# A change to a kernel

A Trainium2 kernel in raw Bass. Each change is traced through the code before it is run; then its result is given, and at the end why.

## The inputs

The reference program's inputs, by name, type and shape:

~~~text
x: float32 [6250, 32]
src: int32 [106250]
dst: int32 [106250]
edge_attr_3: float32 [106250, 3]
L0_gnn_g: float32 [32, 192]
L0_gnn_mu: float32 [6, 3]
L0_gnn_sigma: float32 [6, 3]
L0_gnn_root: float32 [32, 32]
L0_gnn_bias: float32 [32]
L1_gnn_W1_l: float32 [32, 64]
L1_gnn_b1: float32 [64]
L1_gnn_W1_r: float32 [32, 64]
L1_gnn_W2_l: float32 [64, 32]
L1_gnn_b2: float32 [32]
L1_gnn_W2_r: float32 [64, 32]
L2_gnn_stn1_w: float32 [125, 1, 64]
L2_gnn_stn1_b: float32 [64]
L2_gnn_stn2_w: float32 [125, 64, 64]
L2_gnn_stn2_b: float32 [64]
L2_gnn_stn3_w: float32 [64, 64]
L2_gnn_stn3_b: float32 [64]
L2_gnn_stn4_w: float32 [64, 3]
L2_gnn_stn4_b: float32 [3]
L2_gnn_conv_w: float32 [125, 32, 32]
L2_gnn_conv_b: float32 [32]
L3_gnn_W_l_in: float32 [64, 32]
L3_gnn_b_l_in: float32 [64]
L3_gnn_W_r_in: float32 [64, 32]
L3_gnn_W_l_out: float32 [32, 64]
L3_gnn_b_l_out: float32 [32]
L3_gnn_W_r_out: float32 [32, 64]
~~~

## The kernel

This version passes the check below. Parts that the changes do not touch are left out, as marked.

~~~python
from contextlib import ExitStack
import numpy as np
import concourse.bass as bass
from concourse import mybir
F32 = mybir.dt.float32
I32 = mybir.dt.int32
I16 = mybir.dt.int16
BF16 = mybir.dt.bfloat16
F16 = mybir.dt.float16
ALU = mybir.AluOpType
ACT = mybir.ActivationFunctionType
AX = mybir.AxisListType
ENG = mybir.EngineType
ds = bass.ds
P = 128
N = 6250
E = 106250
# ... lines 18 to 28 left out
G = 4
R = 4
STEP = G * R
TILES_N = -(-((E + NB * (P - 1)) // P) // STEP) * STEP
UB = 10
TURN = UB * G
NT = TILES_N // TURN
RUN = 8
PAYW = RUN // 2 + 1
QUADS = P // RUN
TILES_D = -(-((E + (RUN - 1) * NB * NB + NB * (P - RUN)) // P + 1) // STEP) * STEP
UBD = 6
NTD = -(-((E + (RUN - 1) * NB * NB + NB * (P - RUN)) // P + 1) // (UBD * G))
assert NTD * UBD * G <= TILES_D
DSETS = TILES_D * QUADS // P
SSETS = -(-(((E + (RUN - 1) * NB * NB) // RUN + NB * (P - 1)) // P + 1) // 16) * 16
# ... lines 45 to 47 left out
TILES_C = -(-((E + CELLS * (P - 1)) // P) // STEP) * STEP
TD = TILES_D + STEP
TC = TILES_C + G
# ... lines 51 to 58 left out
KS, KD = 5, 3
# ... lines 60 to 62 left out
FAR = float(1 << 20)
RLOC, RSRC, RDLOC, RATT, RFRAC, RROWR, RROWC, RBLK, RW = 0, 1, 2, 3, 6, 9, 10, 11, 12
MSRC, MLOC, MATT, MGAU, MFRAC, MROWR, MROWC, META = 0, 1, 2, 5, 11, 14, 15, 16
DREC = XW + META
# ... lines 67 to 71 left out
def build(nc, A, out, debug=None):
    ctx = ExitStack()
    with ctx:
        uniq = [0]
        def sb_in(c, name, shape, dt=F32):
            uniq[0] += 1
            return c.enter_context(nc.sbuf_tensor(f"{name}_{uniq[0]}", shape, dt))
        phase_sems = []
        def sem_in(c, name):
            uniq[0] += 1
            phase_sems.append(nc.alloc_semaphore(f"{name}_{uniq[0]}"))
            return phase_sems[-1]
# ... lines 84 to 87 left out
        def dram(name, shape, dt=F32):
            return nc.dram_tensor(name, shape, dt).ap()
        ps = ctx.enter_context(nc.psum_tensor("ps", [P, 8, 512], F32))
        rec_d = dram("rec_d", (P * TILES_D, DREC))
        rec_r = dram("rec_r", (P * TILES_N, RW))
        map_dram = {k: dram(f"map_{k}", (MAPLEN,), I32) for k in ("d", "da", "r", "ra", "s", "c1", "c2")}
        QW = C + 1 + 4
        run_rows = dram("run_rows", (P * TILES_D, RUNW // 2))
        loc_d = dram("loc_d", (P * TILES_D,), BF16)
        src_d = dram("src_d", (P * TILES_D,))
        run_ids = dram("run_ids", (P * SSETS, PAYW))
        loc_s = dram("loc_s", (SSETS * RUN * P,), BF16)
        F1, F2 = 64, 32
# ... lines 101 to 107 stand in the diff
        before = sb_in(ctx, "before", [P, P])
        ones = sb_in(ctx, "ones", [P, P])
        lane_c = sb_in(ctx, "lane_c", [P, 1])
        tau = sb_in(ctx, "tau", [P, MQ])
        rl = sb_in(ctx, "rl", [P, TILES_N + STEP, 1])
        delta = sb_in(ctx, "delta", [CELLS, CELLS])
        to_run = sb_in(ctx, "to_run", [P, SSETS], I32)
        maps = {k: sb_in(ctx, f"maps_{k}", [1, tiles], I32) for k, tiles in (
            ("d", TILES_D), ("da", TILES_D), ("r", TILES_N), ("ra", TILES_N), ("s", SSETS), ("c", TILES_C))}
        x_nm = sb_in(ctx, "x_nm", [P, NB, C])
        h1 = sb_in(ctx, "h1", [P, NB * 64])
        pad2, zpad = sb_in(ctx, "pad2", [P, 2, F2 + 4]), sb_in(ctx, "zpad", [P, 2 * (F1 + 1)])
        tick = nc.alloc_semaphore("tick")
        def bcast(ap, shape):
            return ap.to_broadcast(shape)
        def sort_bases(then, c, totals):
            tot_i, nt, st, endt = c["tot_i"], c["nt"], c["st"], c["endt"]
            bins = totals.shape[-1]
            then(nc.vector.tensor_scalar(tot_i[:, :], totals, float(P - 1), None, ALU.add))
# ... lines 127 to 131 left out
        def sort_map(then, c, tag, bins):
# ... lines 133 to 137 left out
            then(nc.vector.tensor_scalar(tb[:, :], tb[:, :], float(bins - 1), None, ALU.min))
# ... lines 139 to 170 left out
            then(nc.vector.tensor_reduce(c["first"][:, :], c["own"][:, :], AX.X, ALU.add))
            then(nc.vector.tensor_scalar(c["first"][:, :], c["first"][:, :], float(P), None, ALU.mult))
# ... lines 173 to 213 left out
            then(nc.vector.scalar_tensor_tensor(out=seen[:, :], in0=seen[:, :], scalar=c["first"][:, 0:1], in1=total[:, :],
                                                op0=ALU.add, op1=ALU.subtract))
# ... lines 216 to 308 left out
        def scatter_rings(c, words):
            return dict(idx=sb_in(c, "sc_idx", [EP, 2, GN], I32), rec=sb_in(c, "sc_rec", [EP, 2, GN, words]),
                        fed=sem_in(c, "fed"), sent=[sem_in(c, f"sent{n}") for n in range(2)])
        def scatter_feed(act, s, row, rec, i, first):
            for n in range(2):
                j = i * (2 * GN) + n * GN
                if not first:
                    act.wait_ge(s["sent"][n], 16 * GN * i)
                nc.scalar.copy(s["idx"][:, n, :], row[:, ds(j, GN)]).then_inc(s["fed"], 1)
                nc.scalar.copy(s["rec"][:, n, :, :], rec[:, ds(j, GN), :]).then_inc(s["fed"], 1)
        def scatter_pool(pool, s, table, rows):
            last_row = nc.gpsimd.to_reg(rows - 1)
            with pool.Fori(0, NTURN) as i:
                for n in range(2):
                    pool.wait_ge(s["fed"], 4 * i + 2 * n + 2)
                    nc.gpsimd.sem_inc(tick, 1)
                    for g in range(GN):
                        nc.gpsimd.indirect_dma_start(
                            out=table, out_offset=bass.IndirectOffsetOnAxis(ap=s["idx"][:, n, g:g + 1], axis=0),
                            in_=s["rec"][:, n, g, :], in_offset=None,
                            bounds_check=last_row, oob_is_err=False).then_inc(s["sent"][n], 16)
        def scatter_done(eng, s):
            for n in range(2):
                eng.wait_ge(s["sent"][n], 16 * GN * NTURN)
        def blank_tables(eng, sem, tables):
            parts, filled = 8, 0
            for table, pad, tiles in tables:
                groups = tiles // 2
                view = table.rearrange("(p t u) w -> p t (u w)", p=P, u=2)
                for q in range(parts):
                    t0, t1 = groups * q // parts, groups * (q + 1) // parts
                    eng.dma_start(view[:, t0:t1, :], bcast(pad.unsqueeze(1), [P, t1 - t0, pad.shape[1]])).then_inc(sem, 16)
# ... lines 341 to 348 left out
        pad1 = sb_in(nat, "pad1", [P, 2, F1 + 4])
        padd = sb_in(nat, "padd", [P, 4, DREC])
        padr = sb_in(nat, "padr", [P, TURN, RW])
        with ExitStack() as c:
# ... lines 353 to 365 left out
            s_src, s_dst, s_att, s_tables, s_out, s_blank, s_io, s_c, s_pads, s_x, s_fill, s_k = (sem_in(c, n) for n in (
                "src_loaded", "dst_loaded", "att_loaded", "tables", "filled", "edges_blanked", "iotas", "consts", "pads", "x_loaded", "prefilled", "chain"))
            with nc.Block() as block:
                @block.sync
                def _(sp):
                    def edges(to, what, p0, p1, cols, sem):
                        rows_in = what[p0 * EJ:p0 * EJ + (p1 - p0) * cols]
                        view = rows_in.rearrange("(p j) -> p j", j=cols) if len(what.shape) == 1 else \
                            rows_in.rearrange("(p j) d -> p j d", j=cols)
                        sp.dma_start(to[p0:p1, 0:cols], view).then_inc(sem, 16)
# ... lines 376 to 386 left out
                    sp.dma_start(mu_b[:, :], bcast(A["L0_gnn_mu"].rearrange("k d -> (k d)").unsqueeze(0),
                                                   [P, KG * KD])).then_inc(s_x, 16)
                    sp.dma_start(sg_b[:, :], bcast(A["L0_gnn_sigma"].rearrange("k d -> (k d)").unsqueeze(0),
                                                   [P, KG * KD])).then_inc(s_x, 16)
# ... lines 391 to 398 left out
                def _(act):
                    act.wait_ge(s_tables, 4)
                    act.wait_ge(s_att, 16 * len(PARTS))
                    parts, groups = 8, TILES_D // 4
                    view = rec_d.rearrange("(p t u) w -> p t (u w)", p=P, u=4)
                    pad = padd[:, :, :].rearrange("p u w -> p (u w)")
                    for q in range(parts):
                        t0, t1 = groups * q // parts, groups * (q + 1) // parts
                        nc.scalar.dma_start(view[:, t0:t1, :], bcast(pad.unsqueeze(1), [P, t1 - t0, 4 * DREC])).then_inc(s_out, 16)
                        act.wait_ge(s_out, 16 * (q + 1))
                @block.gpsimd
                def _(pool):
                    nc.gpsimd.iota(iota_i[:, :], [[1, P]], 0, 0).then_inc(s_io, 1)
                    nc.gpsimd.iota(lane_i[:, :], [[0, 1]], 0, 1).then_inc(s_io, 1)
                    nc.gpsimd.iota(tau_i[:, :], [[1, MQ]], 0, MQ).then_inc(s_io, 1)
# ... lines 414 to 418 left out
                def _(v):
# ... lines 420 to 428 left out
                    nc.vector.memset(padr[:, :, RROWR:RW], FAR).then_inc(s_pads, 1)
                    then(nc.vector.memset(padd[:, :, :], 0.0))
                    then(nc.vector.memset(pad1[:, :, :], 0.0))
                    then(nc.vector.memset(pad2[:, :, :], 0.0))
                    then(nc.vector.memset(zpad[:, :], 0.0))
                    then(nc.vector.memset(padd[:, :, XW + MSRC], float(NO_NODE)))
                    nc.vector.memset(padd[:, :, XW + MLOC], -1.0).then_inc(s_tables, 1)
                    nc.vector.memset(padd[:, :, XW + MROWR:DREC], FAR).then_inc(s_tables, 1)
                    nc.vector.memset(pad1[:, :, F1 + 3], FAR).then_inc(s_tables, 1)
                    nc.vector.memset(pad2[:, :, F2 + 3], FAR).then_inc(s_tables, 1)
                    v.wait_ge(s_io, 3)
                    then(nc.vector.tensor_copy(iota_f[:, :], iota_i[:, :]))
                    then(nc.vector.tensor_copy(lane_c[:, :], lane_i[:, :]))
                    then(nc.vector.tensor_copy(tau[:, :], tau_i[:, :]))
                    then(nc.vector.tensor_scalar(ident[:, :], iota_f[:, :], lane_c[:, 0:1], None, ALU.is_equal))
                    then(nc.vector.tensor_copy(ident_b[:, :], ident[:, :]))
                    then(nc.vector.tensor_scalar(before[:, :], iota_f[:, :], lane_c[:, 0:1], None, ALU.is_gt))
                    sort_consts(then, shared)
                    n_load = 16 * len(PARTS)
                    def keyed(node_i, word):
                        then(nc.vector.tensor_scalar(tmp_i[:, :], node_i[:, :], P - 1, None, ALU.bitwise_and))
# ... lines 450 to 455 left out
                    sort_dve(v, then, srt["r"], key_b[:, :], 50, NB, TILES_N, rec_n[:, :, RROWR], "r")
# ... lines 457 to 460 left out
                    then(nc.vector.tensor_copy(rec_n[:, :, RATT:RATT + KD], att[:, :, :]))
                    cells_dve(then, att[:, :, :], i0, rec_n[:, :, RFRAC:RFRAC + KD], key[:, :])
                    then(nc.vector.scalar_tensor_tensor(out=key_b[:, :], in0=rec_n[:, :, RROWR], scalar=-float(P * TILES_N), in1=key[:, :],
# ... lines 464 to 471 left out
        with ExitStack() as c:
# ... lines 473 to 482 left out
            with nc.Block() as block:
# ... lines 484 to 491 left out
                def _(pool):
                    scatter_pool(pool, rings, rec_r, P * TILES_N)
                @block.sync
                def _(sp):
                    sp.dma_start(g_sb[:, :], A["L0_gnn_g"]).then_inc(s_w, 16)
                    sp.dma_start(root[:, :], A["L0_gnn_root"]).then_inc(s_w, 16)
                    sp.dma_start(b_row[:, :], bcast(A["L0_gnn_bias"].unsqueeze(0), [P, C])).then_inc(s_w, 16)
                    blank_tables(sp, s_filled, ((cell1, pad1[:, :, :].rearrange("p u w -> p (u w)"), TC),
                                                (msg1, zpad[:, 0:2 * (F1 + 1)], TILES_N)))
                    sp.wait_ge(s_w, 48)
                    scatter_done(sp, rings)
                @block.tensor
                def _(pe):
                    pe.wait_ge(s_h, 1)
                    for ch in range(NCH):
                        if ch:
# ... lines 508 to 526 left out
                def _(v):
                    then = chain(v, s_k)
                    then(nc.vector.memset(rl[:, TILES_N:TILES_N + STEP, :], -1.0))
# ... lines 530 to 667 left out
                        nc.vector.tensor_scalar(corr[:, :], corr[:, :], w["first"][:, 0:1], None, ALU.add).then_inc(s_corr, 1)
# ... lines 669 to 671 left out
                        then(nc.vector.tensor_scalar(delta[:, :], w["first"][lanes, 0:1].to_broadcast([CELLS, CELLS]), -1.0 / RUN, None, ALU.mult))
# ... lines 673 to 684 left out
        def split_planes(then, to, rows, rest, t=None):
# ... lines 686 to 700 left out
        def layer_norm(hT, kept=None, planes=None):
            with ExitStack() as c:
# ... lines 703 to 709 left out
                with nc.Block() as block:
# ... lines 711 to 734 left out
                    def _(act):
# ... lines 736 to 740 left out
                        with act.Fori(0, NCH) as ch:
                            act.wait_ge(s_tr, ch + 1)
                            nc.scalar.sem_inc(tick, 1)
                            nc.scalar.copy(hs[:, :, :], h_nm[:, ds(ch * 7, 7), 0:C]).then_inc(s_hs, 1)
# ... lines 745 to 777 left out
        def send_runs(planes):
            W = RUNW
            RING = 4
            UNROLL = 16
            HU = UNROLL // 2
# ... lines 783 to 787 left out
            with ExitStack() as c:
                loc, hot = sb_in(c, "loc", [P, 2, HU, RUN * P], BF16), sb_in(c, "hot", [P, RING, RUN * P], BF16)
                rec, idx = sb_in(c, "rec", [P, UNROLL, RUN * W // 2]), sb_in(c, "idx", [P, 2, HU], I32)
                s_ld = [sem_in(c, f"loaded{u}") for u in range(2)]
                sent = [sem_in(c, f"sent{u}") for u in range(2)]
                s_hot, s_pick, s_fill, s_idx = (sem_in(c, n) for n in ("hot", "picked", "filled", "indexed"))
                with nc.Block() as block:
# ... lines 795 to 829 left out
                    def _(act):
                        def body(i, first):
                            for m in range(UNROLL):
                                k, u = i * UNROLL + m, m // HU
                                if m % HU == 0:
                                    if not first:
                                        act.wait_ge(sent[u], 16 * HU * i)
                                    nc.scalar.copy(idx[:, u, :], to_run[:, ds(i * UNROLL + m, HU)]).then_inc(s_idx, 1)
# ... lines 838 to 842 left out
                    def _(pool):
                        last_row = nc.gpsimd.to_reg(DSETS * P - 1)
                        with pool.Fori(0, TURNS) as i:
                            for m in range(UNROLL):
                                u = m // HU
                                if m % HU == 0:
                                    pool.wait_ge(s_idx, 2 * i + u + 1)
# ... lines 850 to 853 left out
                                nc.gpsimd.indirect_dma_start(
                                    out=out, out_offset=bass.IndirectOffsetOnAxis(ap=idx[:, u, m % HU:m % HU + 1], axis=0),
                                    in_=rec[:, m, :], in_offset=None,
                                    bounds_check=last_row, oob_is_err=False).then_inc(sent[u], 16)
                        for u in range(2):
                            pool.wait_ge(sent[u], 16 * HU * TURNS)
        def sum_runs(acc, planes=None):
            W = RUNW
            view = run_rows.rearrange("(t p) w -> p t w", p=P)
            sums = ps[:, 0:ABANKS, :].rearrange("p b n -> p (b n)")
            with ExitStack() as c:
# ... lines 865 to 880 left out
                with nc.Block() as block:
                    @block.sync
                    def _(sp):
                        with sp.Fori(0, NID) as i:
                            for n in range(R):
# ... lines 886 to 891 left out
                                sp.dma_start(got[:, n, :, :], view[:, ds(t, G), :]).then_inc(s_got[n], 16)
# ... lines 893 to 936 left out
                    def _(v):
                        def node(i, n):
# ... lines 939 to 941 left out
                            nc.vector.tensor_scalar(node_hot[:, n, :], loc[:, n, :], lane_c[:, 0:1], None, ALU.is_equal).then_inc(s_node, 1)
# ... lines 943 to 990 left out
        def job_send_ids(pay, idx, sent, blank, s_blank):
            def pool(eng):
                last_row = nc.gpsimd.to_reg(P * SSETS - 1)
                for b in range(DSETS):
                    nc.gpsimd.indirect_dma_start(
                        out=run_ids, out_offset=bass.IndirectOffsetOnAxis(ap=idx[:, b:b + 1], axis=0),
                        in_=pay[:, b, :], in_offset=None, bounds_check=last_row, oob_is_err=False).then_inc(sent, 16)
                eng.wait_ge(sent, 16 * DSETS)
            return dict(pool=pool, act=lambda eng: blank_tables(eng, s_blank, blank))
        def source_runs(pay, idx):
# ... lines 1001 to 1004 left out
            with ExitStack() as c:
# ... lines 1006 to 1020 left out
                with nc.Block() as block:
# ... lines 1022 to 1037 left out
                    def _(pool):
                        nc.gpsimd.iota(number[:, :], [[P, DSETS]], 0, 1).then_inc(s_num, 1)
# ... lines 1040 to 1068 left out
                    def _(v):
# ... lines 1070 to 1073 left out
                        nc.vector.memset(empty[:, :, PAYW - 1].bitcast(I32), 1 << 20).then_inc(s_empty, 2)
# ... lines 1075 to 1108 left out
        def turn_ids():
            FULL_Q = SSETS * RUN // P
            assert FULL_Q * P == SSETS * RUN and FULL_Q <= 16
            with ExitStack() as c:
# ... lines 1113 to 1115 left out
                s_io, s_loc, s_turned, s_kept, s_idx = (sem_in(c, n) for n in ("loaded", "loc", "turned", "kept", "to_run"))
                with nc.Block() as block:
# ... lines 1118 to 1124 left out
                    def _(v):
# ... lines 1126 to 1129 left out
                        nc.vector.tensor_copy(to_run[:, :], back[:, :, PAYW - 1].bitcast(I32)).then_inc(s_idx, 1)
                        v.wait_ge(s_turned, 1)
                        nc.vector.tensor_copy(by_set[:, :, :].rearrange("p q x -> p (q x)"), turned[:, 0:FULL_Q * P]).then_inc(s_kept, 1)
                        v.wait_ge(s_idx, 1)
# ... lines 1134 to 1164 left out
        def post_hidden(acc, h_nm, mean, wl, wr, b_in, vl, vr, b_out, planes, t_nm=None):
            H = 64
            with ExitStack() as c:
# ... lines 1168 to 1176 left out
                with nc.Block() as block:
# ... lines 1178 to 1216 left out
                    def _(act):
                        act.wait_ge(s_w, 16 * NW)
                        with act.Fori(0, NCH) as ch:
                            act.wait_ge(s_turn, ch + 1)
                            nc.scalar.sem_inc(tick, 1)
                            nc.scalar.copy(both_t[:, :], ps[0:2 * C, 0:2, :].rearrange("p b n -> p (b n)")[:, 0:CHUNK]).then_inc(s_copy, 1)
# ... lines 1223 to 1277 left out
        def elu_of(v, then, low, s_low, s_exp):
            def elu(e, x, view, b, to, sem):
                nc.vector.tensor_scalar(view(low[:, :]), x, b, 0.0, ALU.add, ALU.min).then_inc(s_low, 1)
# ... lines 1281 to 1285 left out
        def job_post_spline(c, acc, count_row, w1, b1, nodes, lent):
# ... lines 1287 to 1308 left out
            def act_chunk(act, ch):
# ... lines 1310 to 1314 left out
                nc.scalar.copy(nodes[:, ds(ch * 7 * H, 7 * H)], ps[:, 4, 0:7 * H]).then_inc(s_out, 1)
# ... lines 1316 to 1392 left out
        def source_order_pass(acc, w1, b1, nodes, row_d):
            RING = 5
            AHEAD = 3
            with ExitStack() as c:
# ... lines 1397 to 1404 left out
                idx, rec = sb_in(c, "idx", [P, UB, G], I32), sb_in(c, "rec", [P, UB, G, DREC])
# ... lines 1406 to 1408 left out
                sent = [sem_in(c, f"sent{n}") for n in range(UB)]
# ... lines 1410 to 1424 left out
                with nc.Block() as block:
                    @block.sync
                    def _(sp):
                        view = rec_r.rearrange("(p t) w -> p (t w)", p=P)
                        def load(i, u):
                            sp.dma_start(rrt[:, u, :, :].rearrange("p t w -> p (t w)"),
                                         view[:, ds(i * (TURN * RW), TURN * RW)]).then_inc(s_ld[u], 16)
# ... lines 1432 to 1440 left out
                    def _(act):
# ... lines 1442 to 1455 left out
                        def fill_meta(i, u):
# ... lines 1457 to 1460 left out
                            nc.scalar.copy(rl[:, ds(i * TURN, TURN), 0], rrt[:, u, :, RLOC]).then_inc(s_meta, 1)
                        def cast(k, m):
                            act.wait_ge(s_hot, k + 1)
                            act.wait_ge(s_turned, k + 1)
                            nc.scalar.copy(ohb[:, m % 2, :, :], oh[:, m % RING, :, :]).then_inc(s_cast, 1)
# ... lines 1466 to 1475 left out
                        def body(ip, first, last):
                            for u in range(2):
                                i = ip * 2 + u
                                more = not (last and u)
                                for n in range(UB):
# ... lines 1481 to 1496 left out
                                    if not (first and u == 0):
                                        act.wait_ge(sent[n], 16 * G * i)
# ... lines 1499 to 1518 left out
                    def _(pool):
                        last_row = nc.gpsimd.to_reg(P * TILES_D - 1)
                        with pool.Fori(0, NT) as i:
                            for n in range(UB):
                                pool.wait_ge(s_fill, i * UB + n + 3)
                                nc.gpsimd.sem_inc(tick, 1)
                                for g in range(G):
                                    nc.gpsimd.indirect_dma_start(
                                        out=rec_d, out_offset=bass.IndirectOffsetOnAxis(ap=idx[:, n, g:g + 1], axis=0),
                                        in_=rec[:, n, g, :], in_offset=None,
                                        bounds_check=last_row, oob_is_err=False).then_inc(sent[n], 16)
                        for n in range(UB):
                            pool.wait_ge(sent[n], 16 * G * NT)
# ... lines 1532 to 1665 left out
        def destination_order_pass(rd, acc, nodes, F, cells, load_weights):
            W = F + 4
            RING = UBD
            AHEAD = 3
            with ExitStack() as c:
# ... lines 1671 to 1675 left out
                idx, rec = sb_in(c, "idx", [P, UBD, G], I32), sb_in(c, "rec", [P, UBD, G, W])
# ... lines 1677 to 1680 left out
                sent = [sem_in(c, f"sent{n}") for n in range(UBD)]
                with nc.Block() as block:
                    @block.sync
                    def _(sp):
                        view = rec_d.rearrange("(p t) w -> p (t w)", p=P)
                        load_weights(sp, s_w)
                        with sp.Fori(0, NTD) as i:
                            for n in range(UBD):
# ... lines 1689 to 1691 left out
                                sp.dma_start(got[:, n, :, :].rearrange("p g w -> p (g w)"),
                                             view[:, ds(k * (G * DREC), G * DREC)]).then_inc(s_got[n], 16)
                        sp.wait_ge(s_w, 32)
                    @block.vector
                    def _(v):
# ... lines 1697 to 1717 left out
                        nc.vector.memset(rd[:, NTD * UBD * G:TD, SRC], float(NO_NODE)).then_inc(s_one, 1)
# ... lines 1719 to 1773 left out
                    def _(act):
                        def cast(k, n):
                            act.wait_ge(s_hot, k + 1)
                            act.wait_ge(s_turned, k + 1)
                            nc.scalar.copy(ohb[:, n % 2, :, :], oh[:, n % RING, :, :]).then_inc(s_cast, 1)
# ... lines 1779 to 1783 left out
                        def turn(i, first, last):
                            for n in range(UBD):
# ... lines 1786 to 1788 left out
                                if not first:
                                    act.wait_ge(sent[n], 16 * G * i)
# ... lines 1791 to 1801 left out
                        def keep_picked(k, n):
                            act.wait_ge(s_pick, k + 3)
                            nc.scalar.copy(rec[:, n, :, 0:F], ps[:, 5 + n % 2, 0:G * F].rearrange("p (g f) -> p g f", g=G)).then_inc(s_fill, 1)
# ... lines 1805 to 1812 left out
                    def _(pool):
                        last_row = nc.gpsimd.to_reg(P * TC - 1)
                        with pool.Fori(0, NTD) as i:
                            for n in range(UBD):
                                pool.wait_ge(s_fill, i * UBD + n + 1 + UBD)
                                nc.gpsimd.sem_inc(tick, 1)
                                for g in range(G):
                                    nc.gpsimd.indirect_dma_start(
                                        out=cells, out_offset=bass.IndirectOffsetOnAxis(ap=idx[:, n, g:g + 1], axis=0),
                                        in_=rec[:, n, g, :], in_offset=None,
                                        bounds_check=last_row, oob_is_err=False).then_inc(sent[n], 16)
                        for n in range(UBD):
                            pool.wait_ge(sent[n], 16 * G * NTD)
        def sum_out_rows(msgs, acc):
            W = AW
            RING = 10
            UNROLL = 2 * RING
# ... lines 1830 to 1836 stand in the diff
                oh, zero = sb_in(c, "oh", [P, RING, G, P], BF16), sb_in(c, "zero", [P, 512], BF16)
                s_msg, s_rem, s_rest, s_sum, s_closed, s_zero, s_kept = (sem_in(c, n) for n in ("messages", "remainder", "rest", "summed", "closed", "zeroed", "kept"))
                s_hot = sem_in(c, "hot")
                s_got = [sem_in(c, f"got{n}") for n in range(RING)]
# ... lines 1841 to 1850 left out
                with nc.Block() as block:
                    @block.sync
                    def _(sp):
                        with sp.Fori(0, TURNS) as i:
                            for m in range(UNROLL):
                                k, n = i * UNROLL + m, m % RING
                                sp.wait_ge(s_sum, k + 1)
                                sp.dma_start(got[:, n, :, :].rearrange("p g w -> p (g w)"), view[:, ds(k * G * W, G * W)]).then_inc(s_got[n], 16)
                    @block.scalar
                    def _(act):
                        with act.Fori(0, TURNS) as i:
                            for m in range(UNROLL):
                                k, n = i * UNROLL + m, m % RING
                                act.wait_ge(s_got[n], 16 * (2 * i + m // RING + 1))
                                nc.scalar.copy(part[:, n, :, 0, :], got[:, n, :, :]).then_inc(s_msg, 1)
# ... lines 1866 to 1908 left out
        def sum_messages(msgs, F, acc, beside):
            W = F + 1
            PITCH = 2 * AW
            RING = 10
            UNROLL = 2 * RING
# ... lines 1914 to 1920 stand in the diff
                s_mid, s_low, s_hot, s_sum, s_closed, s_zero, s_kept = (sem_in(c, n) for n in (
                    "mid", "low", "hot", "summed", "closed", "zeroed", "kept"))
                s_got = [sem_in(c, f"got{n}") for n in range(RING)]
                def upper(t, n):
# ... lines 1925 to 1929 left out
                with nc.Block() as block:
                    @block.sync
                    def _(sp):
                        with sp.Fori(0, TURNS) as i:
                            for m in range(UNROLL):
                                k, n = i * UNROLL + m, m % RING
                                sp.wait_ge(s_sum, k + 1)
                                sp.dma_start(got[:, n, :, :].rearrange("p g w -> p (g w)"), view[:, ds(k * G * W, G * W)]).then_inc(s_got[n], 16)
# ... lines 1938 to 2008 left out
        def pick_act(act, s, k, n):
            act.wait_ge(s["turned"], k + 1 + R)
            act.wait_ge(s["picked"], k + R - 1)
            nc.scalar.copy(s["oht"][:, n % 2, :, :], ps[:, n % 2, :].rearrange("p (g e) -> p g e", g=G)).then_inc(s["copied"], 1)
# ... lines 2013 to 2015 left out
        def to_cells(nodes, pitch, F, cells, load_weights, blank):
            W = F + 4
            with ExitStack() as c:
                s = pick_rings(c)
                idx, rec = sb_in(c, "idx", [P, R, G], I32), sb_in(c, "rec", [P, R, G, W])
                s_w = sem_in(c, "weights")
                filled, s_blank = sem_in(c, "filled"), sem_in(c, "blanked")
                sent = [sem_in(c, f"sent{n}") for n in range(R)]
                with nc.Block() as block:
# ... lines 2025 to 2035 left out
                    def _(pe):
                        nc.tensor.sem_inc(filled, R)
                        pick_pe(pe, s, nodes, F, pitch, filled)
                    @block.scalar
                    def _(act):
                        def fill(i, first):
                            for n in range(R):
                                k, t = i * R + n, i * STEP + n * G
                                pick_act(act, s, k, n)
                                if not first:
                                    act.wait_ge(sent[n], 16 * G * i)
                                nc.scalar.copy(idx[:, n, :], rd[:, ds(t, G), ROWC])
                                nc.scalar.copy(rec[:, n, :, F:W], rd[:, ds(t, G), FRAC:FRAC + 4])
                                act.wait_ge(s["picked"], k + 1 + R)
                                nc.scalar.copy(rec[:, n, :, 0:F], ps[:, 2 + n % 2, 0:G * F].rearrange("p (g f) -> p g f", g=G)).then_inc(filled, 1)
                        turns(act, NID, fill)
                    @block.gpsimd
                    def _(pool):
                        last_row = nc.gpsimd.to_reg(P * TC - 1)
                        with pool.Fori(0, NID) as i:
                            for n in range(R):
                                pool.wait_ge(filled, i * R + n + 1 + R)
                                nc.gpsimd.sem_inc(tick, 1)
                                for g in range(G):
                                    nc.gpsimd.indirect_dma_start(
                                        out=cells, out_offset=bass.IndirectOffsetOnAxis(ap=idx[:, n, g:g + 1], axis=0),
                                        in_=rec[:, n, g, :], in_offset=None,
                                        bounds_check=last_row, oob_is_err=False).then_inc(sent[n], 16)
                        for n in range(R):
                            pool.wait_ge(sent[n], 16 * G * NID)
        def messages(cells, msgs, F, w_sb):
            W = F + 4
            fold = P // F
            rest = 8 // fold
            K = TILES_C // G
            NIC = TILES_C // STEP
            banks = -(-G * rest * F // 512)
            view = cells.rearrange("(p t) w -> p (t w)", p=P)
            with ExitStack() as c:
                cin = sb_in(c, "cin", [P, R, G, W])
                fb = sb_in(c, "fb", [P, R, G, KD, 2])
                pair = sb_in(c, "pair", [P, R, G, 4])
                hf = sb_in(c, "hf", [P, R, G, P])
                hft = sb_in(c, "hft", [P, 2, G, P])
                wy = sb_in(c, "wy", [P, 2, G, rest, F])
                msg = sb_in(c, "msg", [P, R, G, F + 1])
                idx = sb_in(c, "idx", [P, R, G], I32)
                loaded = [sem_in(c, f"loaded{n}") for n in range(R)]
                sent = [sem_in(c, f"sent{n}") for n in range(R)]
                s_basis, s_fold, s_idx, s_turn, s_copy, s_mul, s_wy, s_msg, s_one = (sem_in(c, n) for n in (
                    "basis", "folded", "indexed", "turned", "copied", "multiplied", "weighted", "messages", "ones"))
                with nc.Block() as block:
                    @block.sync
                    def _(sp):
                        def load(k, t, n):
                            sp.wait_ge(s_fold, k + 1)
                            sp.wait_ge(s_idx, k + 1)
                            sp.dma_start(cin[:, n, :, :].rearrange("p g w -> p (g w)"), view[:, ds(t * W, G * W)]).then_inc(loaded[n], 16)
# ... lines 2094 to 2097 left out
                    def _(v):
                        nc.vector.sem_inc(s_fold, R)
                        nc.vector.memset(msg[:, :, :, F:F + 1], 1.0).then_inc(s_one, 1)
                        def prepare(k, i, n):
                            f = cin[:, n, :, F:F + KD]
# ... lines 2103 to 2113 left out
                            nc.vector.tensor_tensor(hf[:, n, :, :].rearrange("p g (c i) -> p g c i", c=fold),
                                                    bcast(cin[:, n, :, 0:F].unsqueeze(2), [P, G, fold, F]),
                                                    bcast(by.unsqueeze(3), [P, G, fold, F]), ALU.mult).then_inc(s_fold, 1)
                        def finish(i, n, k, first):
                            v.wait_ge(s_mul, k + 1 + R)
                            by = pair[:, n, :, :] if fold == 2 else fb[:, n, :, 0, :]
                            b0 = 2 + banks * (n % 2)
                            y = ps[:, b0:b0 + banks, :].rearrange("p b m -> p (b m)")[:, 0:G * rest * F]
                            nc.vector.tensor_tensor(wy[:, n % 2, :, :, :], y.rearrange("p (g c o) -> p g c o", g=G, c=rest),
                                                    bcast(by.unsqueeze(3), [P, G, rest, F]), ALU.mult).then_inc(s_wy, 1)
                            v.wait_ge(s_wy, k + 1 + R)
                            if not first:
                                v.wait_ge(sent[n], 16 * G * i)
                            nc.vector.tensor_reduce(msg[:, n, :, 0:F], wy[:, n % 2, :, :, :].rearrange("p g c o -> p g o c"),
                                                    AX.X, ALU.add).then_inc(s_msg, 1)
                        def turn(i, first, last):
                            for n in range(R):
                                k = i * R + n
                                if not last or n < R - 2:
                                    prepare(k + 2, i + (n + 2) // R, (n + 2) % R)
                                if n:
                                    finish(i, n - 1, k - 1, first)
                                elif not first:
                                    finish(i - 1, R - 1, k - 1, isinstance(i, int) and i == 1)
                            if last:
                                finish(i, R - 1, K - 1, False)
                        prepare(0, 0, 0)
                        prepare(1, 0, 1)
                        turn(0, True, False)
                        turn(1, False, False)
                        with v.Fori(2, NIC - 1) as i:
                            turn(i, False, False)
                        turn(NIC - 1, False, True)
                    @block.scalar
                    def _(act):
                        nc.scalar.sem_inc(s_idx, R)
                        def copy_turned(k, n):
                            act.wait_ge(s_turn, k + 1 + R)
                            act.wait_ge(s_mul, k + R - 1)
                            nc.scalar.copy(hft[:, n % 2, :, :], ps[:, n % 2, :].rearrange("p (g e) -> p g e", g=G)).then_inc(s_copy, 1)
                        def number(i, first, last):
                            for n in range(R):
                                k = i * R + n
                                act.wait_ge(loaded[n], 16 * (i + 1))
                                if not first:
                                    act.wait_ge(sent[n], 16 * G * i)
                                nc.scalar.copy(idx[:, n, :], cin[:, n, :, F + KD]).then_inc(s_idx, 1)
                                if not last or n < R - 1:
                                    copy_turned(k + 1, n + 1)
                        copy_turned(0, 0)
                        number(0, True, False)
                        with act.Fori(1, NIC - 1) as i:
                            number(i, False, False)
                        number(NIC - 1, False, True)
                    @block.tensor
                    def _(pe):
# ... lines 2170 to 2178 left out
                        def turn(i, last):
                            for n in range(R):
# ... lines 2181 to 2186 left out
                                for g in range(G):
                                    w = w_sb[:, ds(ids[g] * F, 50 * F)].rearrange("p (a x) -> p a x", a=2)
                                    if fold == 2:
                                        w = w[:, :, 0:10 * F].rearrange("p a (b y) -> p a b y", b=2)[:, :, :, 0:F]
                                    else:
                                        w = w[:, :, 0:F]
                                    col = g * rest * F
                                    mm = nc.tensor.matmul(ps[:, 2 + banks * (n % 2) + col // 512, col % 512:col % 512 + rest * F],
                                                          hft[:, n % 2, g, :], w, start=True, stop=True)
                                mm.then_inc(s_mul, 1)
                        turn_h(0, 0, True)
                        with pe.Fori(0, NIC - 1) as i:
                            turn(i, False)
                        turn(NIC - 1, True)
# ... lines 2201 to 2207 stand in the diff
                                pool.wait_ge(s_msg, k + 1)
                                pool.wait_ge(s_idx, k + 1 + R)
                                nc.gpsimd.sem_inc(tick, 1)
# ... lines 2211 to 2218 stand in the diff
            T = slice(0, TILES_D)
            with ExitStack() as c:
                w = sort_own(c, sort_shared(c, TILES_D))
                i0, key, key_b = sb_in(c, "i0", [P, TILES_D, KD]), sb_in(c, "key", [P, TILES_D]), sb_in(c, "key_b", [P, TILES_D], BF16)
                k, s_blank = sem_in(c, "chain"), sem_in(c, "blanked")
                with nc.Block() as block:
# ... lines 2225 to 2234 left out
                    def _(v):
                        then = chain(v, k)
                        sort_consts(then, w)
                        new = rd[:, T, NEWP:NEWP + KD]
                        then(nc.vector.tensor_scalar(new, new, 0.0, 1.0, ALU.max, ALU.min))
                        cells_dve(then, new, i0[:, :, :], rd[:, T, FRAC:FRAC + KD], key[:, :])
                        then(nc.vector.scalar_tensor_tensor(out=key_b[:, :], in0=rd[:, T, LOC], scalar=-float(CELLS), in1=key[:, :],
# ... lines 2242 to 2244 left out
        WS = WMAX + 50
        next_phase()
        row_d = sb_in(early, "row_d", [P, TILES_N])
# ... lines 2248 to 2255 left out
        with ExitStack() as d:
            w_sb = sb_in(d, "w_stn2", [P, WS * F1])
# ... lines 2258 to 2266 left out
        with ExitStack() as c:
# ... lines 2268 to 2272 left out
            with ExitStack() as d:
                spare = acc_nm[:, :, :].rearrange("p b w -> p (b w)")
                pay, idx = spare[:, 0:DSETS * PAYW].rearrange("p (b w) -> p b w", w=PAYW), spare[:, DSETS * PAYW:DSETS * (PAYW + 1)].bitcast(I32)
                source_runs(pay, idx)
                next_phase()
                sums = sb_in(d, "sums", [P, NB, F1 + 1])
                blank = ((run_rows, zpad[:, 0:RUNW], TILES_D),)
                with ExitStack() as e:
                    sum_messages(msg1, F1, sums, job_send_ids(pay, idx, sem_in(e, "sent"), blank, sem_in(e, "blanked")))
# ... lines 2282 to 2294 left out
        with ExitStack() as c:
            place_cells(((cell2, pad2[:, :, :].rearrange("p u w -> p (u w)"), TC),))
# ... lines 2297 to 2299 left out
            w_sb = sb_in(c, "w_conv", [P, WS * F2])
            def load_weights(sp, sem):
                n_k = KW - KS - 1
                for q in range(4):
                    k0 = KS * (q // 2) + q % 2
                    sp.dma_start(w_sb[q * F2:(q + 1) * F2, 0:n_k * F2].rearrange("i (k o) -> i k o", o=F2),
# ... lines 2306 to 2312 stand in the diff
                acc = sb_in(d, "acc", [P, NB, AW])
                sum_out_rows(msg2, acc)
                post_rows(acc, True, A["L2_gnn_conv_b"])
        next_phase()
        with ExitStack() as c:
            acc_nm, h_nm = sb_in(c, "acc_nm", [P, NB, AW]), sb_in(c, "h_rows", [P, NB, C + 1])
# ... lines 2319 to 2360 left out
~~~

## The check

Each version is built for the chip and then run in the instruction-level simulator with its race detector on. The run must end, and the outputs must be finite and agree with the reference within bounds. A version can fail by a data race, a semaphore race, a deadlock, NaN or inf, wrong values, a read of memory that it has not written, or a refusal by the build. The simulator fills memory that was never written with NaN and refuses most reads of bytes that still belong to an earlier tile. The race detector takes semaphore waits and drains, with what follows from them, as order. Queue order serves between TensorE's matmuls and transposes, except in the row-tile case below; on another engine it does not order a compute instruction's write after an earlier compute instruction's read, whatever the distance. It also counts as data races, when nothing orders them, two engines on one PSUM bank and 32-partition quadrant, reads included; two matmuls from different row tiles of one tiling mode into one bank and quadrant; and two Pool instructions in which different Q7 cores both read or both write the same 16 partitions, the cores being counted from each operand's start partition. A wait on an engine's compute instruction covers its earlier compute instructions. Most reads of SBUF or PSUM bytes last written under another tensor's name are refused, padding included.

## Change 1, to the kernel above

~~~diff
--- before.py
+++ after.py
@@ -100,8 +100,8 @@
         F1, F2 = 64, 32
         cell1 = dram("cell1", (P * TC, F1 + 4))
         cell2 = dram("cell2", (P * TC, F2 + 4))
-        msg1 = dram("msg1", (P * TILES_N, F1 + 1))
-        msg2 = dram("msg2", (P * TILES_N, F2 + 1))
+        msg1 = dram("msg1", (P * (TILES_N + 1), F1 + 1))
+        msg2 = dram("msg2", (P * (TILES_N + 1), F2 + 1))
         iota_f = sb_in(ctx, "iota_f", [P, P])
         ident = sb_in(ctx, "ident", [P, P])
         ident_b = sb_in(ctx, "ident_b", [P, P], BF16)
@@ -434,12 +434,14 @@
                     then(nc.vector.memset(padd[:, :, XW + MSRC], float(NO_NODE)))
                     nc.vector.memset(padd[:, :, XW + MLOC], -1.0).then_inc(s_tables, 1)
                     nc.vector.memset(padd[:, :, XW + MROWR:DREC], FAR).then_inc(s_tables, 1)
-                    nc.vector.memset(pad1[:, :, F1 + 3], FAR).then_inc(s_tables, 1)
-                    nc.vector.memset(pad2[:, :, F2 + 3], FAR).then_inc(s_tables, 1)
                     v.wait_ge(s_io, 3)
                     then(nc.vector.tensor_copy(iota_f[:, :], iota_i[:, :]))
                     then(nc.vector.tensor_copy(lane_c[:, :], lane_i[:, :]))
                     then(nc.vector.tensor_copy(tau[:, :], tau_i[:, :]))
+                    nc.vector.tensor_scalar(pad1[:, :, F1 + 3], bcast(lane_c[:, 0:1], [P, 2]), float(P * TILES_N), None,
+                                            ALU.add).then_inc(s_tables, 1)
+                    nc.vector.tensor_scalar(pad2[:, :, F2 + 3], bcast(lane_c[:, 0:1], [P, 2]), float(P * TILES_N), None,
+                                            ALU.add).then_inc(s_tables, 1)
                     then(nc.vector.tensor_scalar(ident[:, :], iota_f[:, :], lane_c[:, 0:1], None, ALU.is_equal))
                     then(nc.vector.tensor_copy(ident_b[:, :], ident[:, :]))
                     then(nc.vector.tensor_scalar(before[:, :], iota_f[:, :], lane_c[:, 0:1], None, ALU.is_gt))
@@ -497,7 +499,7 @@
                     sp.dma_start(root[:, :], A["L0_gnn_root"]).then_inc(s_w, 16)
                     sp.dma_start(b_row[:, :], bcast(A["L0_gnn_bias"].unsqueeze(0), [P, C])).then_inc(s_w, 16)
                     blank_tables(sp, s_filled, ((cell1, pad1[:, :, :].rearrange("p u w -> p (u w)"), TC),
-                                                (msg1, zpad[:, 0:2 * (F1 + 1)], TILES_N)))
+                                                (msg1[0:P * TILES_N], zpad[:, 0:2 * (F1 + 1)], TILES_N)))
                     sp.wait_ge(s_w, 48)
                     scatter_done(sp, rings)
                 @block.tensor
@@ -1830,7 +1832,7 @@
             TURNS = NI * R // UNROLL
             assert TURNS * UNROLL == NI * R
             flat = ps[:, 0:ABANKS2, :].rearrange("p b n -> p (b n)")
-            view = msgs.rearrange("(p t) w -> p (t w)", p=P)
+            view = msgs[0:P * TILES_N].rearrange("(p t) w -> p (t w)", p=P)
             with ExitStack() as c:
                 got = sb_in(c, "got", [P, RING, G, W])
                 part = sb_in(c, "part", [P, RING, G, 3, W])
@@ -1914,7 +1916,7 @@
             TURNS = NI * R // UNROLL
             assert TURNS * UNROLL == NI * R and W <= PITCH
             flat = ps[:, 0:ABANKS2, :].rearrange("p b n -> p (b n)")
-            view = msgs.rearrange("(p t) w -> p (t w)", p=P)
+            view = msgs[0:P * TILES_N].rearrange("(p t) w -> p (t w)", p=P)
             with ExitStack() as c:
                 got, mid, low = (sb_in(c, n, [P, RING, G, W]) for n in ("got", "mid", "low"))
                 oh, zero = sb_in(c, "oh", [P, RING, G, P], BF16), sb_in(c, "zero", [P, 512], BF16)
@@ -2201,7 +2203,6 @@
                     @block.gpsimd
                     def _(pool):
                         pool.wait_ge(s_one, 1)
-                        last_row = nc.gpsimd.to_reg(P * TILES_N - 1)
                         with pool.Fori(0, NIC) as i:
                             for n in range(R):
                                 k = i * R + n
@@ -2211,8 +2212,7 @@
                                 for g in range(G):
                                     nc.gpsimd.indirect_dma_start(
                                         out=msgs, out_offset=bass.IndirectOffsetOnAxis(ap=idx[:, n, g:g + 1], axis=0),
-                                        in_=msg[:, n, g, :], in_offset=None,
-                                        bounds_check=last_row, oob_is_err=False).then_inc(sent[n], 16)
+                                        in_=msg[:, n, g, :], in_offset=None).then_inc(sent[n], 16)
                         for n in range(R):
                             pool.wait_ge(sent[n], 16 * G * NIC)
         def place_cells(blank):
@@ -2306,7 +2306,7 @@
                                  A["L2_gnn_conv_w"][k0:k0 + n_k].rearrange("k i o -> i k o")).then_inc(sem, 16)
                 sp.wait_ge(sem, 64)
             to_cells(h_nm[:, :, :].rearrange("p b f -> p (b f)"), C + 1, F2, cell2, load_weights,
-                     ((msg2, zpad[:, 0:2 * (F2 + 1)], TILES_N),))
+                     ((msg2[0:P * TILES_N], zpad[:, 0:2 * (F2 + 1)], TILES_N),))
             messages(cell2, msg2, F2, w_sb)
             next_phase()
             with ExitStack() as d:
~~~

### Trace

1. The hunks in order.
   - `msg1` and `msg2` in DRAM grow by P rows each.
   - The two memsets of `FAR` into `pad1[:, :, F1 + 3]` and `pad2[:, :, F2 + 3]` go. Two `tensor_scalar` adds of `lane_c` and `P * TILES_N` replace them further down, and each still increments `s_tables`.
   - The blanking of `msg1` covers its first `P * TILES_N` rows only.
   - `sum_out_rows` takes `view` from the same first rows.
   - `sum_messages` does likewise.
   - `messages` loses the register `last_row`.
   - Its `indirect_dma_start` loses `bounds_check` and `oob_is_err`.
   - The blanking of `msg2` covers its first rows only.

2. Sizes. N = 6250 over 128 lanes suggests NB = 49, though its line is left out. Then (106250 + 49·127) // 128 = 112473 // 128 = 878, which rounds up to TILES_N = 880, and 880 is a multiple of TURN = 40. So `P * TILES_N` is 112640 and the enlarged tables hold 112768 rows. The new pad values are 112640 + lane, from 112640 to 112767, all within the table. They are below 2^24, so fp32 holds them exactly, and the copy into the I32 `idx` is exact.

3. Is `lane_c` ready when the adds read it? It comes from `then(nc.vector.tensor_copy(lane_c[:, :], lane_i[:, :]))`, after `v.wait_ge(s_io, 3)`, and another `then` for `tau` follows. The body of `chain` is left out. Its use throughout this block for dependent instructions, such as `ident` reading `iota_f`, shows that it orders a write before its next reader. The `then(memset(pad1...))` and `then(memset(pad2...))` likewise stand before the adds. Each input is fp32 [P, 2] in SBUF with step 0, each output is a [P, 2] column, and the scalar is an immediate. VectorE can take that.

4. Does `s_tables` still reach 4? The increments are MLOC, MROWR, `pad1` and `pad2`: four on VectorE. ScalarE's `act.wait_ge(s_tables, 4)` now also depends on `s_io`, which GpSimd raises three times from its iotas. The printed part of that path has no wait on ScalarE, so no cycle appears. The pads' own readers are DMAs in later Blocks, after this one has ended.

5. Does each lane receive its own dump row? `blank_tables` views `cell1` as "(p t u) w -> p t (u w)", so partition p of `pad1` fills rows p·TC onward. `messages` reads `cells` as "(p t) w -> p (t w)", so partition p reads those same rows back. A pad seen on partition p therefore has index 112640 + p. Within one `indirect_dma_start` the 128 pad indices differ, which meets the Trainium skill's DMA rule that destination indices be unique within one DMA.

6. Can an unskipped index lie out of bounds? Cell records carry `rd[..., FRAC:FRAC + 4]`, whose last word is the row in `msgs`. Padding of `rec_d` holds `FAR` there, but it also holds `FAR` in the columns after MROWR. The scatter into `cells` keeps `bounds_check=last_row` at `P * TC - 1`. How ROWC comes out for a padding record is in lines left out. An in-range ROWC with MROWR = 1048576 would be needed, and the printed lines do not show one.

7. Are the enlarged rows read while unwritten? Both summing passes slice to `msgs[0:P * TILES_N]`, and the blanking covers the same rows: 880 / 2 = 440 groups in eight parts. Rows from 112640 up are written only by the scatter and read by nothing printed. Pad records are blanked to zero in their F features and three fractions, so their messages are finite, with 1.0 in the last column from the memset under `s_one`. Reads and values close here.

8. Can two scatters name the same dump row? In `messages`, per slot, the pool waits for `s_msg` and `s_idx`, then issues four DMAs, g = 0 to 3, with no wait between them. If lane p is a pad in tiles g = 0 and g = 1, both DMAs write row 112640 + p of `msgs`. Formerly both indices were 2^20 and were dropped.

9. Do two such tiles occur close together? `TILES_C` is sized for (E + CELLS·(P - 1)) / P tiles, the case in which every cell wastes nearly a whole tile, and is then rounded up to a multiple of 16. Actual cells waste about half a tile on average, so whole tiles remain unused. Wherever the sort places them, partial tiles of separate cells also lack overlapping lanes. If the unused tiles sit at the end, the last slot (k = K - 1, n = 3) has four tiles entirely of pads. All four DMAs then write rows 112640 to 112767.

10. Does anything order those writes? Apart from Pool's waits after the loop, `sent[n]` is awaited only before `idx[:, n]` and `msg[:, n]` are refilled: `act.wait_ge(sent[n], 16 * G * i)` and the same on VectorE. At trip i = 1, slot 0 waits for 64, meaning its four DMAs of trip 0. That orders slot 0 against its own previous trip. It does not order g = 0 against g = 1, nor slot 0 against slot 1. At the last trip the waits on `sent[n]` come only after the loop. The Trainium skill says that DMAs through one engine are not ordered with each other, and that only a completion semaphore gives order. So these DRAM writes to one address are unordered.

11. Does it matter that nobody reads the rows? The values are unharmed, because the slices exclude them. The check, however, counts unordered accesses to the same DRAM memory. Before the change all scatters in one loop had disjoint live rows, so the passing version does not show that overlapping scatters are accepted. Whether the detector resolves an indirect destination to its rows cannot be read from the lines.

12. Weighing. The pad writes on VectorE, the semaphore counts, the slices and the index range all close. The exposed place is the shared dump row per lane, written by several scatters in flight with no wait between them. It occurs on every schedule once two tiles of a slot share a pad lane. A data race on `msg1` in the first `messages` is the likeliest failure. A pass remains possible if the detector does not compare scattered rows.

Verdict before the run: it fails with a data race (chance of passing: 39 in 100).

### Result

The version failed with a data race.

~~~text
RaceCondition: Single-core race (core 0)
WRITE(msg1) without proper synchronization with prior op WRITE(msg1) that updates sent0_318 to 16, but this WRITE only waited on sent0_318 >= 0 since its last clear or decrement (32 increments before that are not counted). Both are SDMA packets (numbered per (queue, engine) ring, over the whole run, in the order their producers registered them): prior is packet #2720 on SWDGE queue 0 (qPoolDynamic) engine 0; current is packet #2721 on SWDGE queue 0 (qPoolDynamic) engine 0: same ring (engine 0), but no packet from #2720 up to (not including) #2721 carries DMB or WB, and a bit on the later packe [cut]
Prior Instruction I-17963 :  PL DMACopy out=[dt.float32@msg1_set:[[65, 112768], [1, 65]]] in=[dt.float32@msg_312_set:[[1040, 128], [1, 65]], dt.int32@idx_313_set:[[16, 128], [1, 1]], R[Pool_last_index_17961]] queue=qPoolDynamic mode=Copy oob_is_err=True cce_op=AluOpType.bypass single_packet=False ant_dge_precooked=False  update:S[sent0_318]+=16
Current Instruction I-17966 :  PL DMACopy out=[dt.float32@msg1_set:[[65, 112768], [1, 65]]] in=[dt.float32@msg_312_set+65:[[1040, 128], [1, 65]], dt.int32@idx_313_set+1:[[16, 128], [1, 1]], R[Pool_last_index_17964]] queue=qPoolDynamic mode=Copy oob_is_err=True cce_op=AluOpType.bypass single_packet=False ant_dge_precooked=False  update:S[sent0_318]+=16
~~~

## Trying a fix

Steps 8 and 10 found it: `idx_313_set` and `idx_313_set+1` are slot 0's g = 0 and g = 1; packets #2720 and #2721 write `msg1` with `sent0_318` awaited only at 0. Every scatter, across slots too, must finish before the next.

~~~diff
--- before.py
+++ after.py
@@ -2214,4 +2214,5 @@
                                         out=msgs, out_offset=bass.IndirectOffsetOnAxis(ap=idx[:, n, g:g + 1], axis=0),
                                         in_=msg[:, n, g, :], in_offset=None).then_inc(sent[n], 16)
+                                    pool.wait_ge(sent[n], 16 * G * i + 16 * (g + 1))
                         for n in range(R):
                             pool.wait_ge(sent[n], 16 * G * NIC)
~~~

After trip i, group g, `sent[n]` stands at 16 * (G * i + g + 1), so each wait covers exactly its own scatter. Pool issues the next only afterwards, which orders shared dump rows across groups, slots and trips, in both calls of `messages`. No engine must act for these waits to end, so no cycle arises. The remaining risk is an unskipped index of `FAR` from a left-out line, now that out-of-range rows are errors; it looks small. Chance of passing: 84 in 100.

The patched version passed the check.

The run confirms that waiting after each scatter removes the race; the patched version was not run on a chip. "Every scatter, across slots too, must finish before the next" is too strong: only scatters that share a dump row need the order, and live rows are disjoint. The patch cures the fault with more order than needed and gives up all overlap between the scatters of `messages`. The change stays whole.

## Why change 1 failed

The deciding rule is the Trainium skill's, on its DMA page: two writes on one ring are not ordered, and a completion wait orders them. Before the change, `bounds_check` together with `FAR` kept the pads from writing at all, so the scatters in flight needed no order among themselves. On a chip the unordered writes would spoil only rows from 112640 up, which both `view` slices exclude, so only the checker objects.

The trace in hindsight. The forecast of a data race was right. Steps 8 and 10 decided it, and they hold.

Recounted: 112473 // 128 = 878, rounded up to 880; 880 · 128 = 112640; 881 · 128 = 112768, as the message prints; slot 0 waits for 16 · 4 · 1 = 64.

Step 2 inferred NB, whose line is left out. Step 6 left ROWC open. Step 9 guessed where unused tiles lie, "If the unused tiles sit at the end", and, with the sort left out, which lanes partial tiles lack; the message instead names slot 0 with the count at 16, likely the first trip.

Step 11's doubt can be narrowed from the printed code: the kernel above passed with four unawaited scatters per slot into one table, in `to_cells` for instance. Overlap of the tables as a whole is therefore not what the detector reports. The message prints no row numbers, but since live rows are disjoint, the rows that overlap are dump rows. The patched version's pass does not add to that, since its scatters in `messages` run one after another.

To carry over. When skipped out-of-bounds scatter entries are redirected to spare rows, check that the rows are distinct across all indirect DMAs in flight together, not just within one, or that a completion wait separates them; this check reports the overlap even if nothing reads the rows.
